# A change to a kernel

A Trainium2 kernel in Tile for eight cores. Each change is traced through the code before it is run; then its result is given, and at the end why.

## The inputs

From the reference program:

~~~python
kernel_name = 'mk_vit_tower_d1_tok_img1024_r4_e47d9e'
~~~

The reference program's inputs, by name, type and shape, before any split over the cores:

~~~text
x: bfloat16 [64, 3, 96, 96]
L0_tok_cls_token: bfloat16 [1, 1, 256]
L0_tok_cls_pos_embedding: bfloat16 [1, 1, 256]
L0_tok_ln1_g: bfloat16 [768]
L0_tok_ln1_b: bfloat16 [768]
L0_tok_W: bfloat16 [768, 256]
L0_tok_bias: bfloat16 [256]
L0_tok_ln2_g: bfloat16 [256]
L0_tok_ln2_b: bfloat16 [256]
L0_attn_Wqkv: bfloat16 [256, 768]
L0_attn_bqkv: bfloat16 [768]
L0_attn_Wout: bfloat16 [256, 256]
L0_attn_bout: bfloat16 [256]
L0_ffn_W1: bfloat16 [1024, 256]
L0_ffn_b1: bfloat16 [1024]
L0_ffn_W2: bfloat16 [256, 1024]
L0_ffn_b2: bfloat16 [256]
~~~

## The kernel

This version passes the check below.

~~~python
from contextlib import ExitStack
import numpy as np
import ml_dtypes
import concourse.bass as bass
import concourse.tile as tile
from concourse import mybir
from concourse.libnrt import PhysicalAddress
from concourse.replica_groups import get_dma_mask_from_physical
ACT = mybir.ActivationFunctionType
ALU = mybir.AluOpType
AX = mybir.AxisListType
F32 = mybir.dt.float32
BF = mybir.dt.bfloat16
EPS = 1e-5
MAGIC = 12582912.0
B, NT, D, NH = 8, 37, 256, 16
TOK = B * NT
TILES = [(0, 111), (111, 111), (222, 74)]
PAD = 27
def input_shard_spec():
    return {"x": (("core_a", "core_b", "hbm"), None, None, None)}
def _tables():
    f32 = np.float32
    om = 1.0 / (f32(10000.0) ** (np.arange(64, dtype=f32) / f32(63)))
    yy, xx = np.meshgrid(np.arange(6, dtype=f32), np.arange(6, dtype=f32), indexing="ij")
    yv = yy.reshape(-1)[:, None] * om[None]
    xv = xx.reshape(-1)[:, None] * om[None]
    pe = np.concatenate([np.sin(xv), np.cos(xv), np.sin(yv), np.cos(yv)], axis=1)
    pe37 = np.concatenate([np.zeros((1, 256)), pe], axis=0)
    inv = 1.0 / (f32(10000.0) ** (np.arange(0, 16, 2, dtype=f32) / f32(16)))
    fr = np.arange(37, dtype=f32)[:, None] * inv[None]
    emb = np.concatenate([fr, fr], axis=1)
    p = np.arange(128)
    cosT = np.cos(emb).T[p % 16]
    sinT = np.sin(emb).T[p % 16]
    hm = (p[:, None] // 16 == np.arange(8)[None]).astype(f32)
    pe111 = np.zeros((128, 256), f32)
    pe111[:111] = np.tile(pe37, (3, 1))
    nsel = -(p[:, None] == 1).astype(f32)
    cf = np.concatenate([cosT, sinT, hm, pe111, nsel], axis=1).astype(f32)
    cls = (np.arange(111) % 37 == 0).astype(f32)
    rows = np.zeros((128, 222), f32)
    rows[0, :111] = cls
    rows[1, :111] = cls
    rows[2, :111] = 1 - cls
    rows[0, 111:] = 1 - cls
    cb = np.concatenate([np.eye(128), rows, cosT, sinT], axis=1).astype(ml_dtypes.bfloat16)
    return cf, cb
def _phys_on_chip(arm, rank):
    want = arm.logical - arm.logical % 8 + rank
    base = arm.pa.phys - arm.pa.phys % 8
    for k in range(8):
        pa = PhysicalAddress.from_phys(base + k, arm.pa.node_id)
        if pa.to_logical() == want:
            return pa
    raise AssertionError
def kernel(tc, ins, outs):
    nc = tc.nc
    pe, ve, act, gp, sp = nc.tensor, nc.vector, nc.scalar, nc.gpsimd, nc.sync
    cf_np, cb_np = _tables()
    cf_d = nc.inline_tensor(cf_np, name="cf_table")
    cb_d = nc.inline_tensor(cb_np, name="cb_table")
    x, out = ins["x"], outs[0]
    A = lambda n: ins[n]
    out_rows = out[:, :, :].rearrange("b n d -> (b n) d")
    with (
        tc.sbuf_pool(name="sb", bufs=1) as sb,
        tc.psum_pool(name="pm", bufs=2) as pm,
        tc.psum_pool(name="pw", bufs=1) as pw,
        ExitStack() as phase,
    ):
        act.preload_act_table_set("natural_log_exp_and_others")
        def S(shape, dt, name):
            return sb.tile(shape, dt, name=name)
        def P(shape, dt=F32):
            return pm.tile(shape, dt, name="mm")
        def PW(shape, dt=F32):
            return pw.tile(shape, dt, name="pw")
        pE = phase.enter_context(tc.psum_pool(name="pE", bufs=5))
        ET = mybir.EngineType
        man = ExitStack()
        man.enter_context(tc.manual_schedule(engines={ET.PE, ET.DVE, ET.Activation, ET.Pool}))
        X = S([96, 3, 768], BF, "X")
        Xr = S([96, 3, 6, 128], BF, "Xr")
        Wt = S([128, 2, 3, 256], BF, "Wt")
        g1 = S([128, 2, 3], BF, "g1")
        bl1 = S([128, 2, 3], BF, "bl1")
        cb = S([128, cb_np.shape[1]], BF, "cb")
        cf = S([128, cf_np.shape[1]], F32, "cf")
        xv = x.rearrange("b c (t r) w -> c b t (r w)", r=8)
        onesb = S([128, 128], BF, "onesb")
        ve.memset(onesb[:], 1.0)
        sp.dma_start(out=Wt[:].rearrange("p t c d -> p t (c d)"), in_=A("L0_tok_W").rearrange("(t p c) d -> p t (c d)", p=128, c=3))
        act.dma_start(out=cb[:], in_=cb_d[:, :])
        sp.dma_start(out=X[:, 0, :], in_=xv[0])
        act.dma_start(out=X[:, 1, :], in_=xv[1])
        sp.dma_start(out=X[:, 2, :], in_=xv[2])
        gp.dma_start(out=g1[:], in_=A("L0_tok_ln1_g").rearrange("(t p c) -> p t c", p=128, c=3))
        gp.dma_start(out=bl1[:], in_=A("L0_tok_ln1_b").rearrange("(t p c) -> p t c", p=128, c=3))
        v3 = S([3, 256], BF, "v3")
        vecs = {n: S([1, 256], BF, "v" + n) for n in ("L0_tok_bias", "L0_tok_ln2_g", "L0_attn_bout", "L0_ffn_b2")}
        bq6 = S([6, 128], BF, "bq6")
        b1r = S([2, 1024], BF, "b1r")
        Wqkv = S([128, 2, 768], BF, "Wqkv")
        Wout = S([128, 2, 256], BF, "Wout")
        W1 = S([128, 8, 256], BF, "W1")
        W2 = S([128, 2, 1024], BF, "W2")
        row = lambda n: A(n).rearrange("(o d) -> o d", o=1)
        act.dma_start(out=vecs["L0_tok_bias"][:], in_=row("L0_tok_bias"))
        sp.dma_start(out=vecs["L0_tok_ln2_g"][:], in_=row("L0_tok_ln2_g"))
        gp.dma_start(out=v3[0:1, :], in_=A("L0_tok_cls_token").rearrange("a o d -> (a o) d"))
        gp.dma_start(out=v3[1:2, :], in_=A("L0_tok_cls_pos_embedding").rearrange("a o d -> (a o) d"))
        gp.dma_start(out=v3[2:3, :], in_=row("L0_tok_ln2_b"))
        gp.dma_start(out=bq6[:], in_=A("L0_attn_bqkv").rearrange("(o d) -> o d", d=128))
        act.dma_start(out=cf[:], in_=cf_d[:, :])
        sp.dma_start(out=Wqkv[:], in_=A("L0_attn_Wqkv").rearrange("(c p) d -> p c d", p=128))
        sp.dma_start(out=Wout[:], in_=A("L0_attn_Wout").rearrange("(c p) d -> p c d", p=128))
        gp.dma_start(out=vecs["L0_attn_bout"][:], in_=row("L0_attn_bout"))
        gp.dma_start(out=vecs["L0_ffn_b2"][:], in_=row("L0_ffn_b2"))
        sp.dma_start(out=W1[:], in_=A("L0_ffn_W1").rearrange("(c p) d -> p c d", p=128))
        sp.dma_start(out=W2[:], in_=A("L0_ffn_W2").rearrange("(c p) d -> p c d", p=128))
        for o_ in range(2):
            sp.dma_start(out=b1r[o_ : o_ + 1, :], in_=row("L0_ffn_b1"))
        ident = cb[:, 0:128]
        sel3 = cb[0:3, 128:239]
        selp = cb[0:1, 239:350]
        cosH, sinH = cb[:, 350:387], cb[:, 387:424]
        cosT, sinT, hm = cf[:, 0:37], cf[:, 37:74], cf[:, 74:82]
        peT = cf[0:111, 82:338]
        nsel = cf[0:2, 338:339]
        ones1 = onesb[0:1, 0:128]
        ones2 = onesb[0:2, 0:111]
        onesc = onesb[:, 0:1]
        epsc = S([128, 1], F32, "epsc")
        ve.memset(epsc[:], EPS)
        XP = TOK + 37
        xT = S([128, 6, XP], BF, "xT")
        xsq = S([128, 6, XP], BF, "xsq")
        ve.memset(xT[:].rearrange("p k (b n) -> p k b n", n=NT)[:, :, :, 0:1], 0.0)
        for t_ in (xT, xsq):
            ve.memset(t_[:, :, TOK:], 0.0)
        aT = S([128, 2, TOK + PAD], BF, "aT")
        qT = S([128, 2, TOK + PAD], BF, "qT")
        kT = S([128, 2, TOK + PAD], BF, "kT")
        for t_ in (aT, qT, kT):
            ve.memset(t_[:, :, TOK:], 0.0)
        km = S([128, 2, 8, TOK + PAD], BF, "km")
        ve.memset(km[:, :, :, TOK:], 0.0)
        onesF = S([128, 128], F32, "onesF")
        ve.memset(onesF[:], 1.0)
        NM = [S([128, 128], BF, f"nm{g}") for g in range(4)]
        for nm in NM:
            ve.memset(nm[:], 0.0)
        F16 = mybir.dt.float16
        m1536 = S([128, 1], F32, "m1536")
        ve.memset(m1536[:], -1536.0)
        mhalf = S([111, 1], F32, "mhalf")
        ve.memset(mhalf[:], -0.5)
        Wrot = S([128, 2, 512], BF, "Wrot")
        wv_ = Wqkv[:, :, 0:512].rearrange("p c (h d two) -> p c h d two", d=8, two=2)
        wr_ = Wrot[:].rearrange("p c (h two d) -> p c h two d", d=8, two=2)
        br4 = S([4, 128], BF, "br4")
        b4 = bq6[0:4, :].rearrange("p (h d two) -> p h d two", d=8, two=2)
        r4 = br4[:].rearrange("p (h two d) -> p h two d", d=8, two=2)
        sel = S([128, 16, 64], BF, "sel")
        Vb = S([128, B, 8, 34], BF, "Vb")
        PT = S([128, B, 8 * NT + PAD], BF, "PT")
        ident16 = S([128, 128], F16, "ident16")
        gp.memset(sel[:].bitcast(F32), 0.0)
        gp.tensor_copy(out=sel[:, :, 0:NT], in_=ident[:, 0:16].unsqueeze(2).to_broadcast([128, 16, NT]))
        gp.tensor_scalar(out=r4[:, :, 0, :], in0=b4[:, :, :, 1], scalar1=-1.0, scalar2=1.0, op0=ALU.mult, op1=ALU.mult)
        gp.tensor_copy(out=r4[:, :, 1, :], in_=b4[:, :, :, 0])
        for c in range(2):
            gp.tensor_scalar(out=wr_[:, c, :, 0, :], in0=wv_[:, c, :, :, 1], scalar1=-1.0, scalar2=1.0, op0=ALU.mult, op1=ALU.mult)
            gp.tensor_copy(out=wr_[:, c, :, 1, :], in_=wv_[:, c, :, :, 0])
        gp.memset(Vb[:].bitcast(F32), 0.0)
        for hh in range(2):
            gp.memset(Vb[64 * hh : 64 * hh + 37, :, :, 17 * hh + 16 : 17 * hh + 17], 1.0)
        gp.memset(PT[:, :, 8 * NT :], 1.0)
        gp.tensor_copy(out=ident16[:], in_=ident)
        land = [S([n, 7, 256], BF, f"land{i}") for i, (t0, n) in enumerate(TILES)]
        for l in land:
            gp.memset(l[:].bitcast(F32), 0.0)
        def warm(w_, k):
            for _ in range(k):
                pe.matmul(w_[:], lhsT=onesb[:], rhs=onesb[:, 0:1].to_broadcast([128, 512]), start=True, stop=True)
        warm(pE.tile([128, 512], F32, name="z"), 7)
        csp = PW([128, 256])
        for j in range(6):
            pe.matmul(csp[:], lhsT=g1[:, j % 2, j // 2 : j // 2 + 1].to_broadcast([128, 128]), rhs=Wt[:, j % 2, j // 2, :], start=(j == 0), stop=(j == 5))
        gU, gW = S([128, 6, 256], BF, "gU"), S([128, 6, 258], BF, "gW")
        ve.memset(gW[:, :, 256:257], 1.0)
        CSn = S([128, 256], BF, "CSn")
        act.activation(out=CSn[:], in_=csp[:], func=ACT.Copy, scale=-1.0 / 768.0)
        for c, js in enumerate(((0, 1, 2), (3, 4), (5,))):
            for j in js:
                ve.tensor_scalar(out=gU[:, j, :], in0=Wt[:, j % 2, j // 2, :], scalar1=g1[:, j % 2, j // 2 : j // 2 + 1], scalar2=None, op0=ALU.mult)
            ve.tensor_copy(out=Xr[:, c].rearrange("p w (r e) -> p w r e", r=8), in_=X[:, c, :].rearrange("p (r w e) -> p w r e", r=8, w=6))
        zps = []
        for c in range(3):
            ps = pE.tile([128, 6, 96], BF, name="z") if c == 2 else P([128, 6, 96], BF)
            for w in range(6):
                pe.transpose(ps[:, w, :], Xr[:, c, w], ident[0:96, 0:96])
            src = ps[:].rearrange("p w (b h t) -> p t b h w", b=8, h=6)
            dst = [xT[:, 2 * c + t, 0:TOK].rearrange("p (b n) -> p b n", n=NT)[:, :, 1:].rearrange("p b (h w) -> p b h w", h=6) for t in range(2)]
            act.copy(dst[0], src[:, 0])
            ve.tensor_tensor(out=gW[:, 2 * c : 2 * c + 2, 0:256], in0=gU[:, 2 * c : 2 * c + 2, :], in1=CSn[:].unsqueeze(1).to_broadcast([128, 2, 256]), op=ALU.add)
            ve.tensor_copy(out=dst[1], in_=src[:, 1])
        for c in range(3):
            act.activation(out=xsq[:, 2 * c, 0:TOK], in_=xT[:, 2 * c, 0:TOK], func=ACT.Square)
            ve.tensor_tensor(out=xsq[:, 2 * c + 1, 0:TOK], in0=xT[:, 2 * c + 1, 0:TOK], in1=xT[:, 2 * c + 1, 0:TOK], op=ALU.mult)
        zps = [pE.tile([128, 512], F32, name="z") for _ in range(3)]
        for c in range(3):
            for i, (t0, n) in enumerate(TILES):
                for j in (2 * c, 2 * c + 1):
                    pe.matmul(zps[i][0:111, 0:257], lhsT=xT[:, j, t0 : t0 + 111], rhs=gW[:, j, 0:257], start=(j == 0), stop=(j == 5))
        stp = P([111, 3])
        for i in range(3):
            for j in range(6):
                pe.matmul(stp[:, i : i + 1], lhsT=xsq[:, j, 111 * i : 111 * i + 111], rhs=onesc, start=(j == 0), stop=(j == 5))
        sums = S([111, 3], F32, "sums")
        for i in range(3):
            ve.tensor_copy(out=sums[:, i : i + 1], in_=zps[i][0:111, 256:257])
        musq = S([111, 3], F32, "musq")
        ve.scalar_tensor_tensor(out=musq[:], in0=sums[:], scalar=1.0 / 768.0**2, in1=sums[:], op0=ALU.mult, op1=ALU.mult)
        var1 = S([111, 3], F32, "var1")
        ve.scalar_tensor_tensor(out=var1[:], in0=stp[:], scalar=1.0 / 768.0, in1=musq[:], op0=ALU.mult, op1=ALU.subtract)
        lnv = S([111, 3], F32, "lnv")
        act.activation(out=lnv[:], in_=var1[:], func=ACT.Ln, bias=epsc[0:111, :])
        sd = S([111, 3], F32, "sd")
        act.activation(out=sd[:], in_=lnv[:], func=ACT.Exp, scale=0.5)
        e2 = S([111, 3], F32, "e2")
        ve.tensor_scalar(out=e2[:], in0=var1[:], scalar1=EPS, scalar2=EPS * EPS, op0=ALU.mult, op1=ALU.add)
        bw = PW([128, 256])
        for j in range(6):
            pe.matmul(bw[:], lhsT=bl1[:, j % 2, j // 2 : j // 2 + 1].to_broadcast([128, 128]), rhs=Wt[:, j % 2, j // 2, :], start=(j == 0), stop=False)
        pe.matmul(bw[:], lhsT=ones1, rhs=vecs["L0_tok_bias"][:], start=False, stop=True)
        bW = S([128, 256], F32, "bW")
        act.copy(bW[:], bw[:])
        adp = pE.tile([128, 512], F32, name="z")
        pe.matmul(adp[0:111, 0:256], lhsT=sel3, rhs=v3[:], start=True, stop=True)
        ADD = S([111, 256], F32, "ADD")
        ve.tensor_tensor(out=ADD[:], in0=adp[0:111, 0:256], in1=peT, op=ALU.add)
        tb_ = P([128, 16], BF)
        pe.transpose(tb_[:, 0:6], bq6[:], ident[0:6, 0:6])
        pe.transpose(tb_[:, 8:12], br4[:], ident[0:4, 0:4])
        bqc, brc = S([128, 6], F32, "bqc"), S([128, 4], F32, "brc")
        bvb = S([128, 2], BF, "bvb")
        ve.tensor_copy(out=bqc[:], in_=tb_[:, 0:6])
        ve.tensor_copy(out=brc[:], in_=tb_[:, 8:12])
        ve.tensor_copy(out=bvb[:], in_=tb_[:, 4:6])
        g2p = P([111, 256])
        pe.matmul(g2p[:], lhsT=selp, rhs=vecs["L0_tok_ln2_g"][:], start=True, stop=True)
        G2 = S([111, 256], F32, "G2")
        act.copy(G2[:], g2p[:])
        BO, B2 = S([111, 256], F32, "BO"), S([111, 256], F32, "B2")
        def rsqrt(out_, var, bias, n, tag):
            l = S([128, 1], F32, "ln" + tag)
            act.activation(out=l[0:n, :], in_=var, func=ACT.Ln, bias=bias)
            act.activation(out=out_, in_=l[0:n, :], func=ACT.Exp, scale=-0.5)
        def stats(src, n, tag):
            st = S([128, 6], F32, "st" + tag)
            ve.bn_stats(out=st[0:n, :], in_=src)
            mv = S([128, 2], F32, "mv" + tag)
            ve.bn_aggr(out=mv[0:n, :], in_=st[0:n, :])
            return mv
        TN = [n for _, n in TILES]
        tl = lambda w, dt, nm: [S([111, w], dt, f"{nm}{i}") for i in range(3)]
        ZS, U, H, AA, R2, R3, HB = tl(256, F32, "zs"), tl(256, F32, "u"), tl(256, F32, "h"), tl(256, BF, "a"), tl(1, F32, "r2"), tl(1, F32, "r3"), tl(256, F32, "hb")
        MV2, MV3 = {}, {}
        def f_zs(i):
            n = TN[i]
            ve.scalar_tensor_tensor(out=ZS[i][0:n, :], in0=bW[0:n, :], scalar=sd[0:n, i : i + 1], in1=zps[i][0:n, 0:256], op0=ALU.mult, op1=ALU.add)
        def f_s2(i):
            n = TN[i]
            MV2[i] = stats(ZS[i][0:n, :], n, f"b{i}")
            rsqrt(R2[i][0:n, :], MV2[i][0:n, 1:2], e2[0:n, i : i + 1], n, f"b{i}")
        def f_u(i):
            n = TN[i]
            ve.scalar_tensor_tensor(out=U[i][0:n, :], in0=ZS[i][0:n, :], scalar=MV2[i][0:n, 0:1], in1=G2[0:n, :], op0=ALU.subtract, op1=ALU.mult)
        def f_h(i):
            n = TN[i]
            ve.scalar_tensor_tensor(out=H[i][0:n, :], in0=U[i][0:n, :], scalar=R2[i][0:n, :], in1=ADD[0:n, :], op0=ALU.mult, op1=ALU.add)
        def f_hb(i):
            n = TN[i]
            gp.tensor_tensor(out=HB[i][0:n, :], in0=H[i][0:n, :], in1=BO[0:n, :], op=ALU.add)
        def f_s3(i):
            n = TN[i]
            MV3[i] = stats(H[i][0:n, :], n, f"c{i}")
            rsqrt(R3[i][0:n, :], MV3[i][0:n, 1:2], epsc[0:n, :], n, f"c{i}")
        def f_a(i):
            t0, n = TILES[i]
            ve.tensor_scalar(out=AA[i][0:n, :], in0=H[i][0:n, :], scalar1=MV3[i][0:n, 0:1], scalar2=R3[i][0:n, :], op0=ALU.subtract, op1=ALU.mult)
        def f_t(i):
            t0, n = TILES[i]
            ps = P([128, 2, 112], BF)
            for c in range(2):
                pe.transpose(ps[:, c, 0:n], AA[i][0:n, 128 * c : 128 * c + 128], ident[0:n, 0:n])
            act.copy(aT[:, :, t0 : t0 + n], ps[:, :, 0:n])
        AB = [S([128, 4], F32, f"ab{w}") for w in range(2)]
        WS, TH = [S([128, 1], F32, f"ws{w}") for w in range(2)], [S([128, 2], F32, f"th{w}") for w in range(2)]
        junk = S([128, 2048], BF, "junk")
        def w_abs(w, k):
            Wf = (W1, W2)[w][:].rearrange("p a b -> p (a b)")[:, 512 * k : 512 * k + 512]
            act.activation(out=junk[:, 512 * k : 512 * k + 512], in_=Wf, func=ACT.Abs, accum_out=AB[w][:, k : k + 1])
        TPW = {}
        def w_thr_pe(w):
            TPW[w] = PW([128, 4])
            pe.matmul(TPW[w][:], lhsT=onesF[:], rhs=AB[w][:], start=True, stop=True)
        def w_thr_ve(w):
            sm = S([128, 1], F32, f"sm{w}")
            ve.tensor_reduce(out=sm[:], in_=TPW[w][:], axis=AX.X, op=ALU.add)
            ve.tensor_scalar(out=WS[w][:], in0=sm[:], scalar1=1.0 / 262144.0, scalar2=EPS, op0=ALU.mult, op1=ALU.max)
            ve.tensor_scalar(out=TH[w][:, 0:1], in0=WS[w][:], scalar1=0.5, scalar2=None, op0=ALU.mult)
            ve.tensor_scalar(out=TH[w][:, 1:2], in0=WS[w][:], scalar1=-0.5, scalar2=None, op0=ALU.mult)
        def w_thr(w):
            w_thr_pe(w)
            w_thr_ve(w)
        ws1, ws2 = WS
        f_zs(0)
        f_zs(1)
        f_s2(0)
        f_s2(1)
        w_abs(0, 0)
        f_u(0)
        f_zs(2)
        bop = PW([111, 256])
        for c in range(2):
            pe.matmul(bop[:], lhsT=bvb[:, c : c + 1].to_broadcast([128, 111]), rhs=Wout[:, c, :], start=(c == 0), stop=False)
        pe.matmul(bop[:], lhsT=ones1[:, 0:111], rhs=vecs["L0_attn_bout"][:], start=False, stop=True)
        b2p = P([111, 256])
        pe.matmul(b2p[:], lhsT=ones1[:, 0:111], rhs=vecs["L0_ffn_b2"][:], start=True, stop=True)
        w_abs(0, 1)
        f_h(0)
        f_u(1)
        f_s2(2)
        w_abs(0, 2)
        f_s3(0)
        f_h(1)
        w_abs(0, 3)
        f_u(2)
        f_s3(1)
        act.copy(BO[:], bop[:])
        wz = pE.tile([128, 512], F32, name="z")
        warm(wz, 13)
        w_thr(0)
        f_a(0)
        f_t(0)
        act.copy(B2[:], b2p[:])
        f_h(2)
        f_a(1)
        f_s3(2)
        warm(wz, 2)
        f_t(1)
        w_abs(1, 0)
        f_a(2)
        warm(wz, 3)
        f_t(2)
        w_abs(1, 1)
        for i in range(3):
            f_hb(i)
        rws = S([128, 2], F32, "rws")
        for w in range(1):
            ve.reciprocal(out=rws[:, w : w + 1], in_=WS[w][:])
        b1f, b1h, b1t, b1p = S([2, 1024], F32, "b1f"), S([2, 1024], BF, "b1h"), S([2, 1024], F32, "b1t"), S([2, 1024], BF, "b1p")
        gp.tensor_scalar(out=b1f[:], in0=b1r[:], scalar1=rws[0:2, 0:1], scalar2=1.0, op0=ALU.mult, op1=ALU.mult)
        gp.tensor_copy(out=b1h[:], in_=b1f[:])
        TB = [S([128, 2048], BF, "T" + tag) for tag in "12"]
        TA = [[S([128, 1024], BF, f"t{q_}{tag}") for q_ in "ab"] for tag in "01"]
        def compare(half):
            Wf = W1[:].rearrange("p a b -> p (a b)")
            k_ = slice(1024 * half, 1024 * half + 1024)
            ta, tb = TA[half]
            ve.tensor_scalar(out=ta[:], in0=Wf[:, k_], scalar1=TH[0][:, 0:1], scalar2=None, op0=ALU.is_gt)
            ve.tensor_scalar(out=tb[:], in0=Wf[:, k_], scalar1=TH[0][:, 1:2], scalar2=None, op0=ALU.is_lt)
        def compare_end(half):
            ta, tb = TA[half]
            ve.tensor_tensor(out=TB[0][:, 1024 * half : 1024 * half + 1024], in0=ta[:], in1=tb[:], op=ALU.subtract)
        W2m = S([128, 2048], F32, "W2m")
        def round2(half):
            k_ = slice(1024 * half, 1024 * half + 1024)
            Wf = W2[:].rearrange("p a b -> p (a b)")
            gp.tensor_scalar(out=W2m[:, k_], in0=Wf[:, k_], scalar1=rws[:, 1:2], scalar2=MAGIC, op0=ALU.mult, op1=ALU.add)
            gp.tensor_scalar(out=W2m[:, k_], in0=W2m[:, k_], scalar1=MAGIC + 1.0, scalar2=MAGIC - 1.0, op0=ALU.min, op1=ALU.max)
            gp.tensor_scalar(out=TB[1][:, k_], in0=W2m[:, k_], scalar1=-MAGIC, scalar2=1.0, op0=ALU.add, op1=ALU.mult)
        T1T = S([128, 2, 1024], BF, "T1T")
        T2T = S([128, 8, 256], BF, "T2T")
        t1v = TB[0][:].rearrange("p (a b) -> p a b", a=8)
        t2v = TB[1][:].rearrange("p (a b) -> p a b", a=2)
        def turn1(a0, c):
            ps = P([128, 4, 128], BF)
            for a_ in range(4):
                pe.transpose(ps[:, a_, :], t1v[:, a0 + a_, 128 * c : 128 * c + 128], ident)
            act.copy(T1T[:, c, 128 * a0 : 128 * a0 + 512], ps[:].rearrange("p a b -> p (a b)"))
        def turn2(a_, k0):
            ps = P([128, 4, 128], BF)
            for k in range(4):
                pe.transpose(ps[:, k, :], t2v[:, a_, 128 * (k0 + k) : 128 * (k0 + k) + 128], ident)
            act.copy(T2T[:, k0 : k0 + 4, 128 * a_ : 128 * a_ + 128], ps[:])
        cosB, sinB = (t_.unsqueeze(1).to_broadcast([128, B, NT]) for t_ in (cosT, sinT))
        cosHB, sinHB = (t_.unsqueeze(1).to_broadcast([128, B, NT]) for t_ in (cosH, sinH))
        v_ = lambda T: T.rearrange("p (b n) -> p b n", n=NT)
        def qk_mm(which, c):
            col = 256 * which + 128 * c
            r_ = []
            for Wm in (Wqkv, Wrot):
                t_ = pE.tile([128, 512], F32, name="z")[:, 0:TOK]
                for kk in range(2):
                    pe.matmul(t_, lhsT=Wm[:, kk, col : col + 128], rhs=aT[:, kk, 0:TOK], start=(kk == 0), stop=(kk == 1))
                r_.append(t_)
            return r_
        def rope_evac(which, c):
            r_ = []
            for k, (src, bias) in enumerate(zip(qk[which, c], (bqc, brc))):
                t_ = S([128, TOK], BF, f"qb{which}{c}{k}")
                act.activation(out=t_[:], in_=src, func=ACT.Identity, bias=bias[:, 2 * which + c : 2 * which + c + 1])
                r_.append(t_)
            return r_
        def rope(which, c, src, dst):
            t1, t2 = S([128, TOK], BF, f"t1{which}{c}"), S([128, TOK], BF, f"t2{which}{c}")
            j = 2 * which + c
            if src is None:
                pq, pr = qk[which, c]
                ve.scalar_tensor_tensor(out=v_(t1[:]), in0=v_(pq), scalar=bqc[:, j : j + 1], in1=cosB, op0=ALU.add, op1=ALU.mult)
                ve.scalar_tensor_tensor(out=v_(t2[:]), in0=v_(pr), scalar=brc[:, j : j + 1], in1=sinB, op0=ALU.add, op1=ALU.mult)
            else:
                ve.tensor_tensor(out=v_(t1[:]), in0=v_(src[0][:]), in1=cosHB, op=ALU.mult)
                ve.tensor_tensor(out=v_(t2[:]), in0=v_(src[1][:]), in1=sinHB, op=ALU.mult)
            ve.tensor_tensor(out=dst[:, c, 0:TOK], in0=t1[:], in1=t2[:], op=ALU.add)
        qk = {}
        qk[1, 0] = qk_mm(1, 0)
        qk[1, 1] = qk_mm(1, 1)
        k1 = rope_evac(1, 1)
        rope(1, 0, None, kT)
        rope(1, 1, k1, kT)
        qk[0, 0] = qk_mm(0, 0)
        q0 = rope_evac(0, 0)
        qk[0, 1] = qk_mm(0, 1)
        q1 = rope_evac(0, 1)
        for v in range(8):
            o_, i_, s_ = km[:, :, v, 0:TOK], kT[:, :, 0:TOK], hm[:, v : v + 1]
            if v in (1, 3):
                act.activation(out=o_, in_=i_, func=ACT.Copy, scale=s_)
            elif v == 7:
                gp.tensor_scalar(out=o_, in0=i_, scalar1=s_, scalar2=1.0, op0=ALU.mult, op1=ALU.mult)
            else:
                ve.tensor_scalar(out=o_, in0=i_, scalar1=s_, scalar2=None, op0=ALU.mult)
        rope(0, 0, q0, qT)
        rope(0, 1, q1, qT)
        gp.tensor_tensor(out=b1t[:], in0=b1h[:], in1=nsel.to_broadcast([2, 1024]), op=ALU.mult)
        gp.tensor_tensor(out=b1p[:], in0=b1f[:], in1=b1t[:], op=ALU.add)
        def v_mm(b0):
            vp = P([128, 4, 128])
            for b in range(b0, b0 + 4):
                for hh in range(2):
                    for kk in range(2):
                        pe.matmul(vp[64 * hh : 64 * hh + 37, b - b0, :], lhsT=aT[:, kk, NT * b : NT * b + 37], rhs=Wqkv[:, kk, 512 + 128 * hh : 640 + 128 * hh], start=(kk == 0), stop=(kk == 1))
            return vp
        def v_copy(vp, b0, hh):
            act.copy(
                Vb[64 * hh : 64 * hh + 37, b0 : b0 + 4, :, 17 * hh : 17 * hh + 16],
                vp[64 * hh : 64 * hh + 37].rearrange("p b (h d) -> p b h d", d=16),
            )
        phase.close()
        pS = phase.enter_context(tc.psum_pool(name="pS", bufs=2, reuse_waits="tile"))
        pT = phase.enter_context(tc.psum_pool(name="pT", bufs=2, reuse_waits="tile"))
        pA = phase.enter_context(tc.psum_pool(name="pA", bufs=1, reuse_waits="tile"))
        atT = S([128, 2, TOK], BF, "atT")
        NMT, AT, AN = {}, {}, {}
        def score(g):
            for c in range(2):
                Sp = pS.tile([128, 512], F32, name="Sp")
                for i in range(2):
                    b = 2 * g + i
                    pe.matmul(Sp[64 * i : 64 * i + 64, 0:296], lhsT=qT[:, c, NT * b : NT * b + 64], rhs=km[:, c, :, NT * b : NT * b + 37], start=True, stop=True)
                ve.tensor_reduce(out=NM[g][:, 8 * c : 8 * c + 8], in_=Sp[:, 0:296].rearrange("p (h n) -> p h n", n=NT), axis=AX.X, op=ALU.max, negate=True)
        def turn_max(g):
            ps = PW([128, 128], BF)
            pe.transpose(ps[:], NM[g][:], ident)
            NMT[g] = S([128, 128], BF, f"nmT{g}")
            act.copy(NMT[g][:], ps[:])
        def scoreT(g, i):
            b = 2 * g + i
            st = pT.tile([128, 8, NT], F32, name="st")
            for c in range(2):
                for v in range(8):
                    pe.matmul(st[64 * c : 64 * c + 64, v, :], lhsT=sel[:, 8 * c + v, :], rhs=NMT[g][:, 64 * i : 64 * i + 37], start=True, stop=False)
                    pe.matmul(st[64 * c : 64 * c + 37, v, :], lhsT=km[:, c, v, NT * b : NT * b + 37], rhs=qT[:, c, NT * b : NT * b + 37], start=False, stop=True)
            act.activation(out=PT[:, b, 0:296], in_=st[:].rearrange("p h n -> p (h n)"), func=ACT.Exp, scale=0.25)
        def pv(g):
            at = pA.tile([128, 8, 34], F32, name="at")
            for i in range(2):
                b = 2 * g + i
                for v in range(8):
                    pe.matmul(at[64 * i : 64 * i + 64, v, :], lhsT=PT[:, b, NT * v : NT * v + 64], rhs=Vb[:, b, v, :], start=True, stop=True)
            AT[g] = at
        def norm(g):
            atv = AT[g][:].rearrange("p v (c e) -> p c v e", e=17)
            rc = S([128, 2, 8], F32, f"rc{g}")
            ve.reciprocal(out=rc[:].unsqueeze(3), in_=atv[:, :, :, 16:17])
            an = S([128, 2, 8, 16], BF, f"an{g}")
            ve.tensor_tensor(out=an[:], in0=atv[:, :, :, 0:16], in1=rc[:].unsqueeze(3).to_broadcast([128, 2, 8, 16]), op=ALU.mult)
            AN[g] = an
        def turn_out(g):
            ps = PW([128, 2, 128], BF)
            for c in range(2):
                pe.transpose(ps[:, c, :], AN[g][:, c].rearrange("p v e -> p (v e)"), ident)
            act.copy(
                atT[:, :, 74 * g : 74 * g + 74].rearrange("p c (i n) -> p c i n", n=NT),
                ps[:].rearrange("p c (i n) -> p c i n", i=2)[:, :, :, 0:37],
            )
        xqT = S([128, 2, TOK], BF, "xqT")
        H2, H2B, XN, XR, XQ, AM, R4 = tl(256, F32, "h2_"), tl(256, F32, "h2b"), tl(256, F32, "xn"), tl(256, F32, "xr"), tl(256, BF, "xq"), tl(4, F32, "am"), tl(1, F32, "r4")
        VE = tl(1, F32, "ve")
        OP, MV4 = {}, {}
        def proj(i):
            t0, n = TILES[i]
            op = (PW if i == 2 else P)([111, 256])
            for c in range(2):
                pe.matmul(op[0:n, :], lhsT=atT[:, c, t0 : t0 + n], rhs=Wout[:, c, :], start=(c == 0), stop=(c == 1))
            OP[i] = op
        def a_h(i):
            n = TN[i]
            ve.tensor_tensor(out=H2[i][0:n, :], in0=OP[i][0:n, :], in1=HB[i][0:n, :], op=ALU.add)
        def a_s(i):
            n = TN[i]
            MV4[i] = stats(H2[i][0:n, :], n, f"d{i}")
            if i == 0:
                rsqrt(R4[i][0:n, :], MV4[i][0:n, 1:2], epsc[0:n, :], n, f"d{i}")
            else:
                ve.tensor_scalar(out=VE[i][0:n, :], in0=MV4[i][0:n, 1:2], scalar1=EPS, scalar2=None, op0=ALU.add)
                gp.tensor_tensor(out=R4[i][0:n, :], in0=VE[i][0:n, :], in1=mhalf[0:n, :], op=ALU.pow)
            gp.tensor_tensor(out=H2B[i][0:n, :], in0=H2[i][0:n, :], in1=B2[0:n, :], op=ALU.add)
        def a_n(i):
            n = TN[i]
            am, xn = AM[i], XN[i]
            ve.tensor_scalar(out=xn[0:n, :], in0=H2[i][0:n, :], scalar1=MV4[i][0:n, 0:1], scalar2=R4[i][0:n, :], op0=ALU.subtract, op1=ALU.mult)
            ve.tensor_reduce(out=am[0:n, 0:1], in_=xn[0:n, :], axis=AX.X, op=ALU.max, apply_absolute_value=True)
        def a_m(i):
            n = TN[i]
            am = AM[i]
            ve.tensor_scalar(out=am[0:n, 1:2], in0=am[0:n, 0:1], scalar1=EPS, scalar2=1.0 / 127.0, op0=ALU.max, op1=ALU.mult)
        def a_r(i):
            n = TN[i]
            ve.reciprocal(out=AM[i][0:n, 2:3], in_=AM[i][0:n, 1:2])
        def a_q1(i):
            n = TN[i]
            ve.tensor_scalar(out=XR[i][0:n, :], in0=XN[i][0:n, :], scalar1=AM[i][0:n, 2:3], scalar2=MAGIC, op0=ALU.mult, op1=ALU.add)
        def a_q2(i):
            n = TN[i]
            ve.tensor_scalar(out=XQ[i][0:n, :], in0=XR[i][0:n, :], scalar1=MAGIC, scalar2=AM[i][0:n, 1:2], op0=ALU.subtract, op1=ALU.mult)
        w_abs(1, 2)
        score(0)
        w_abs(1, 3)
        score(1)
        turn_max(0)
        w_thr_pe(1)
        vps = [v_mm(0)]
        v_copy(vps[0], 0, 0)
        compare(0)
        w_thr_ve(1)
        ve.reciprocal(out=rws[:, 1:2], in_=WS[1][:])
        round2(0)
        round2(1)
        v_copy(vps[0], 0, 1)
        turn_max(1)
        vps.append(v_mm(4))
        scoreT(0, 0)
        scoreT(0, 1)
        compare_end(0)
        score(2)
        turn1(0, 0)
        pv(0)
        v_copy(vps[1], 4, 0)
        norm(0)
        turn_max(2)
        compare(1)
        v_copy(vps[1], 4, 1)
        scoreT(1, 0)
        scoreT(1, 1)
        score(3)
        compare_end(1)
        turn_out(0)
        turn1(0, 1)
        pv(1)
        norm(1)
        turn_max(3)
        scoreT(2, 0)
        scoreT(2, 1)
        turn_out(1)
        turn1(4, 0)
        proj(0)
        pv(2)
        a_h(0)
        a_s(0)
        norm(2)
        a_n(0)
        scoreT(3, 0)
        turn1(4, 1)
        a_m(0)
        a_r(0)
        scoreT(3, 1)
        act.preload_act_table_set("gelu_and_others")
        a_q1(0)
        turn_out(2)
        a_q2(0)
        proj(1)
        pv(3)
        a_h(1)
        a_s(1)
        norm(3)
        phase.close()
        pF = phase.enter_context(tc.psum_pool(name="pF", bufs=2, reuse_waits="tile"))
        pG = phase.enter_context(tc.psum_pool(name="pG", bufs=1, reuse_waits="tile"))
        def a_t(i):
            t0, n = TILES[i]
            ps = pG.tile([128, 2, 112], BF, name="xt")
            for c in range(2):
                pe.transpose(ps[:, c, 0:n], XQ[i][0:n, 128 * c : 128 * c + 128], ident[0:n, 0:n])
            act.copy(xqT[:, :, t0 : t0 + n], ps[:, :, 0:n])
        G, GS, GQ, GQT, GT, FP, O = tl(1024, BF, "g"), tl(6, F32, "gs"), tl(1024, F16, "gq"), [S([128, 8, 112], BF, f"gqT{i}") for i in range(3)], {}, {}, [S([n, 256], BF, f"o{i}") for i, (_, n) in enumerate(TILES)]
        def b_f1(i, k):
            t0, n = TILES[i]
            cols = slice(512 * k, 512 * k + 512)
            ps = pF.tile([111, 512], F32, name="f1")
            pe.matmul(ps[0:n, :], lhsT=ones2[:, 0:n], rhs=b1p[:, cols], start=True, stop=False)
            for c in range(2):
                pe.matmul(ps[0:n, :], lhsT=xqT[:, c, t0 : t0 + n], rhs=T1T[:, c, cols], start=False, stop=(c == 1))
            act.activation(out=G[i][0:n, cols], in_=ps[0:n, :], func=ACT.Gelu, scale=ws1[0:n, :])
        def b_red(i, k):
            n = TN[i]
            gs = GS[i]
            ve.tensor_reduce(out=gs[0:n, k : k + 1], in_=G[i][0:n, 512 * k : 512 * k + 512], axis=AX.X, op=ALU.max, apply_absolute_value=True)
            if k == 0:
                ve.tensor_scalar(out=gs[0:n, 2:3], in0=gs[0:n, 0:1], scalar1=EPS, scalar2=None, op0=ALU.max)
        def b_s1(i):
            n = TN[i]
            gs = GS[i]
            ve.tensor_scalar(out=gs[0:n, 3:4], in0=gs[0:n, 1:2], scalar1=gs[0:n, 2:3], scalar2=1.0 / 127.0, op0=ALU.max, op1=ALU.mult)
        def b_s2(i):
            n = TN[i]
            gs = GS[i]
            ve.reciprocal(out=gs[0:n, 4:5], in_=gs[0:n, 3:4])
        def b_q(i):
            n = TN[i]
            ve.tensor_scalar(out=GQ[i][0:n, :], in0=G[i][0:n, :], scalar1=GS[i][0:n, 4:5], scalar2=1536.0, op0=ALU.mult, op1=ALU.add)
        def b_t(i):
            n = TN[i]
            tp = pG.tile([128, 8, 112], F16, name="gt")
            for hc in range(8):
                pe.transpose(tp[:, hc, 0:n], GQ[i][0:n, 128 * hc : 128 * hc + 128], ident16[0:n, 0:n])
            GT[i] = tp
        def b_e(i):
            n = TN[i]
            act.activation(out=GQT[i][:, 0:4, 0:n], in_=GT[i][:, 0:4, 0:n], func=ACT.Identity, bias=m1536[:])
            ve.tensor_scalar(out=GQT[i][:, 4:8, 0:n], in0=GT[i][:, 4:8, 0:n], scalar1=1536.0, scalar2=None, op0=ALU.subtract)
        def b_s3(i):
            n = TN[i]
            ve.tensor_scalar(out=GS[i][0:n, 5:6], in0=GS[i][0:n, 3:4], scalar1=ws2[0:n, :], scalar2=None, op0=ALU.mult)
        def b_f2(i):
            n = TN[i]
            FP[i] = pG.tile([111, 256], F32, name="fp")
            for hc in range(8):
                pe.matmul(FP[i][0:n, :], lhsT=GQT[i][:, hc, 0:n], rhs=T2T[:, hc, :], start=(hc == 0), stop=(hc == 7))
        def b_o(i):
            t0, n = TILES[i]
            ve.scalar_tensor_tensor(out=O[i][:], in0=FP[i][0:n, :], scalar=GS[i][0:n, 5:6], in1=H2B[i][0:n, :], op0=ALU.mult, op1=ALU.add)
            sp.dma_start(out=out_rows[t0 : t0 + n, :], in_=O[i][:])
        a_t(0)
        b_f1(0, 0)
        b_f1(0, 1)
        a_n(1)
        a_m(1)
        a_r(1)
        a_q1(1)
        turn_out(3)
        a_q2(1)
        proj(2)
        b_red(0, 0)
        a_t(1)
        a_h(2)
        a_s(2)
        b_red(0, 1)
        turn2(0, 0)
        b_f1(1, 0)
        b_s1(0)
        turn2(0, 4)
        b_f1(1, 1)
        b_s2(0)
        b_q(0)
        a_n(2)
        a_m(2)
        a_r(2)
        b_t(0)
        turn2(1, 0)
        turn2(1, 4)
        a_q1(2)
        a_q2(2)
        b_red(1, 0)
        b_s3(0)
        b_e(0)
        a_t(2)
        b_red(1, 1)
        b_s1(1)
        b_f2(0)
        b_s2(1)
        b_q(1)
        b_f1(2, 0)
        b_f1(2, 1)
        b_o(0)
        b_t(1)
        b_s3(1)
        b_e(1)
        b_red(2, 0)
        b_f2(1)
        b_red(2, 1)
        b_s1(2)
        b_s3(2)
        b_s2(2)
        b_q(2)
        b_t(2)
        b_o(1)
        b_e(2)
        b_f2(2)
        b_o(2)
        man.close()
        with tc.collective(replica_groups=[list(range(8))], shared_outs=[l[:] for l in land], sems=3) as cc:
            for arm in tc.SwitchCoreId([mybir.EngineType.Pool], n=128):
                r = arm.logical % 8
                root = _phys_on_chip(arm, 0)
                if r == 0:
                    cc.wait_entry_barrier(synchronizes=[])
                    total = sum(bin(get_dma_mask_from_physical(_phys_on_chip(arm, s).phys, root.phys)).count("1") for s in range(1, 8))
                    for i in range(3):
                        cc.wait_inc(cc.sems[i], total, acquire=[land[i][:]])
                else:
                    for i in range(3):
                        cc.remote_dma(
                            land[i][:, r - 1, :], O[i][:], remote_sem=cc.sems[i], pid=root.pnc, routing_id=root.rid,
                            dma_engine_mask=get_dma_mask_from_physical(arm.pa.phys, root.phys),
                        )
        for i, (t0, n) in enumerate(TILES):
            dst = out_rows[TOK:, :].rearrange("(r m) d -> m r d", m=TOK)[t0 : t0 + n]
            sp.dma_start(out=dst, in_=land[i][:])
~~~

## The check

Each version is built for the chip and then run in the instruction-level simulator with its race detector on. The run must end, and the outputs must be finite and agree with the reference within bounds. A version can fail by a data race, a semaphore race, a deadlock, NaN or inf, wrong values, a read of memory that it has not written, or a refusal by the build. The simulator fills memory that was never written with NaN and refuses most reads of bytes that still belong to an earlier tile. Tile gives a tile its slot at its first write; tiles of one tag take their slots in the order in which the code first writes them, while other ready work may be reordered; a deadlock over slots is found when the kernel is built.

## Change 1, to the kernel above

~~~diff
--- before.py
+++ after.py
@@ -246,9 +246,6 @@
         pe.transpose(tb_[:, 8:12], br4[:], ident[0:4, 0:4])
         bqc, brc = S([128, 6], F32, "bqc"), S([128, 4], F32, "brc")
         bvb = S([128, 2], BF, "bvb")
-        ve.tensor_copy(out=bqc[:], in_=tb_[:, 0:6])
-        ve.tensor_copy(out=brc[:], in_=tb_[:, 8:12])
-        ve.tensor_copy(out=bvb[:], in_=tb_[:, 4:6])
         g2p = P([111, 256])
         pe.matmul(g2p[:], lhsT=selp, rhs=vecs["L0_tok_ln2_g"][:], start=True, stop=True)
         G2 = S([111, 256], F32, "G2")
@@ -317,11 +314,17 @@
             w_thr_pe(w)
             w_thr_ve(w)
         ws1, ws2 = WS
+        w_abs(0, 0)
+        w_abs(0, 1)
         f_zs(0)
         f_zs(1)
         f_s2(0)
         f_s2(1)
-        w_abs(0, 0)
+        w_abs(0, 2)
+        w_abs(0, 3)
+        ve.tensor_copy(out=bvb[:], in_=tb_[:, 4:6])
+        ve.tensor_copy(out=bqc[:], in_=tb_[:, 0:6])
+        ve.tensor_copy(out=brc[:], in_=tb_[:, 8:12])
         f_u(0)
         f_zs(2)
         bop = PW([111, 256])
@@ -330,33 +333,34 @@
         pe.matmul(bop[:], lhsT=ones1[:, 0:111], rhs=vecs["L0_attn_bout"][:], start=False, stop=True)
         b2p = P([111, 256])
         pe.matmul(b2p[:], lhsT=ones1[:, 0:111], rhs=vecs["L0_ffn_b2"][:], start=True, stop=True)
-        w_abs(0, 1)
         f_h(0)
         f_u(1)
         f_s2(2)
-        w_abs(0, 2)
         f_s3(0)
         f_h(1)
-        w_abs(0, 3)
         f_u(2)
         f_s3(1)
         act.copy(BO[:], bop[:])
         wz = pE.tile([128, 512], F32, name="z")
-        warm(wz, 13)
-        w_thr(0)
+        warm(wz, 12)
         f_a(0)
         f_t(0)
+        f_h(2)
         act.copy(B2[:], b2p[:])
-        f_h(2)
+        f_s3(2)
         f_a(1)
-        f_s3(2)
+        w_thr_pe(0)
+        warm(wz, 1)
+        f_t(1)
+        f_a(2)
+        w_abs(1, 0)
+        warm(wz, 4)
+        f_t(2)
         warm(wz, 2)
-        f_t(1)
-        w_abs(1, 0)
-        f_a(2)
-        warm(wz, 3)
-        f_t(2)
+        w_thr_ve(0)
         w_abs(1, 1)
+        w_abs(1, 2)
+        w_abs(1, 3)
         for i in range(3):
             f_hb(i)
         rws = S([128, 2], F32, "rws")
@@ -409,6 +413,18 @@
                     pe.matmul(t_, lhsT=Wm[:, kk, col : col + 128], rhs=aT[:, kk, 0:TOK], start=(kk == 0), stop=(kk == 1))
                 r_.append(t_)
             return r_
+        def v_mm(b0):
+            vp = P([128, 4, 128])
+            for b in range(b0, b0 + 4):
+                for hh in range(2):
+                    for kk in range(2):
+                        pe.matmul(vp[64 * hh : 64 * hh + 37, b - b0, :], lhsT=aT[:, kk, NT * b : NT * b + 37], rhs=Wqkv[:, kk, 512 + 128 * hh : 640 + 128 * hh], start=(kk == 0), stop=(kk == 1))
+            return vp
+        def v_copy(vp, b0, hh):
+            act.copy(
+                Vb[64 * hh : 64 * hh + 37, b0 : b0 + 4, :, 17 * hh : 17 * hh + 16],
+                vp[64 * hh : 64 * hh + 37].rearrange("p b (h d) -> p b h d", d=16),
+            )
         def rope_evac(which, c):
             r_ = []
             for k, (src, bias) in enumerate(zip(qk[which, c], (bqc, brc))):
@@ -437,6 +453,7 @@
         q0 = rope_evac(0, 0)
         qk[0, 1] = qk_mm(0, 1)
         q1 = rope_evac(0, 1)
+        vps = [v_mm(0), v_mm(4)]
         for v in range(8):
             o_, i_, s_ = km[:, :, v, 0:TOK], kT[:, :, 0:TOK], hm[:, v : v + 1]
             if v in (1, 3):
@@ -449,18 +466,6 @@
         rope(0, 1, q1, qT)
         gp.tensor_tensor(out=b1t[:], in0=b1h[:], in1=nsel.to_broadcast([2, 1024]), op=ALU.mult)
         gp.tensor_tensor(out=b1p[:], in0=b1f[:], in1=b1t[:], op=ALU.add)
-        def v_mm(b0):
-            vp = P([128, 4, 128])
-            for b in range(b0, b0 + 4):
-                for hh in range(2):
-                    for kk in range(2):
-                        pe.matmul(vp[64 * hh : 64 * hh + 37, b - b0, :], lhsT=aT[:, kk, NT * b : NT * b + 37], rhs=Wqkv[:, kk, 512 + 128 * hh : 640 + 128 * hh], start=(kk == 0), stop=(kk == 1))
-            return vp
-        def v_copy(vp, b0, hh):
-            act.copy(
-                Vb[64 * hh : 64 * hh + 37, b0 : b0 + 4, :, 17 * hh : 17 * hh + 16],
-                vp[64 * hh : 64 * hh + 37].rearrange("p b (h d) -> p b h d", d=16),
-            )
         phase.close()
         pS = phase.enter_context(tc.psum_pool(name="pS", bufs=2, reuse_waits="tile"))
         pT = phase.enter_context(tc.psum_pool(name="pT", bufs=2, reuse_waits="tile"))
@@ -549,33 +554,29 @@
         def a_q2(i):
             n = TN[i]
             ve.tensor_scalar(out=XQ[i][0:n, :], in0=XR[i][0:n, :], scalar1=MAGIC, scalar2=AM[i][0:n, 1:2], op0=ALU.subtract, op1=ALU.mult)
-        w_abs(1, 2)
+        v_copy(vps[0], 0, 0)
         score(0)
-        w_abs(1, 3)
         score(1)
         turn_max(0)
+        v_copy(vps[0], 0, 1)
+        compare(0)
+        turn_max(1)
+        scoreT(0, 0)
+        scoreT(0, 1)
         w_thr_pe(1)
-        vps = [v_mm(0)]
-        v_copy(vps[0], 0, 0)
-        compare(0)
+        v_copy(vps[1], 4, 0)
+        v_copy(vps[1], 4, 1)
+        compare_end(0)
+        score(2)
         w_thr_ve(1)
         ve.reciprocal(out=rws[:, 1:2], in_=WS[1][:])
         round2(0)
         round2(1)
-        v_copy(vps[0], 0, 1)
-        turn_max(1)
-        vps.append(v_mm(4))
-        scoreT(0, 0)
-        scoreT(0, 1)
-        compare_end(0)
-        score(2)
         turn1(0, 0)
         pv(0)
-        v_copy(vps[1], 4, 0)
         norm(0)
         turn_max(2)
         compare(1)
-        v_copy(vps[1], 4, 1)
         scoreT(1, 0)
         scoreT(1, 1)
         score(3)
@@ -589,26 +590,26 @@
         scoreT(2, 1)
         turn_out(1)
         turn1(4, 0)
+        pv(2)
         proj(0)
-        pv(2)
+        norm(2)
         a_h(0)
+        scoreT(3, 0)
         a_s(0)
-        norm(2)
+        turn_out(2)
+        scoreT(3, 1)
+        turn1(4, 1)
         a_n(0)
-        scoreT(3, 0)
-        turn1(4, 1)
+        act.preload_act_table_set("gelu_and_others")
+        pv(3)
+        norm(3)
         a_m(0)
+        proj(1)
         a_r(0)
-        scoreT(3, 1)
-        act.preload_act_table_set("gelu_and_others")
         a_q1(0)
-        turn_out(2)
+        a_h(1)
         a_q2(0)
-        proj(1)
-        pv(3)
-        a_h(1)
         a_s(1)
-        norm(3)
         phase.close()
         pF = phase.enter_context(tc.psum_pool(name="pF", bufs=2, reuse_waits="tile"))
         pG = phase.enter_context(tc.psum_pool(name="pG", bufs=1, reuse_waits="tile"))
@@ -665,62 +666,62 @@
         def b_o(i):
             t0, n = TILES[i]
             ve.scalar_tensor_tensor(out=O[i][:], in0=FP[i][0:n, :], scalar=GS[i][0:n, 5:6], in1=H2B[i][0:n, :], op0=ALU.mult, op1=ALU.add)
-            sp.dma_start(out=out_rows[t0 : t0 + n, :], in_=O[i][:])
+            act.dma_start(out=out_rows[t0 : t0 + n, :], in_=O[i][:])
+        turn_out(3)
         a_t(0)
         b_f1(0, 0)
-        b_f1(0, 1)
+        proj(2)
         a_n(1)
+        a_h(2)
         a_m(1)
+        a_s(2)
         a_r(1)
         a_q1(1)
-        turn_out(3)
+        b_f1(0, 1)
         a_q2(1)
-        proj(2)
         b_red(0, 0)
         a_t(1)
-        a_h(2)
-        a_s(2)
-        b_red(0, 1)
+        a_n(2)
         turn2(0, 0)
         b_f1(1, 0)
-        b_s1(0)
+        a_m(2)
+        b_red(0, 1)
+        a_r(2)
+        a_q1(2)
+        a_q2(2)
         turn2(0, 4)
         b_f1(1, 1)
+        b_s1(0)
+        a_t(2)
         b_s2(0)
         b_q(0)
-        a_n(2)
-        a_m(2)
-        a_r(2)
+        b_red(1, 0)
+        b_f1(2, 0)
         b_t(0)
+        b_f1(2, 1)
+        b_e(0)
         turn2(1, 0)
         turn2(1, 4)
-        a_q1(2)
-        a_q2(2)
-        b_red(1, 0)
-        b_s3(0)
-        b_e(0)
-        a_t(2)
         b_red(1, 1)
         b_s1(1)
-        b_f2(0)
+        b_s3(0)
         b_s2(1)
         b_q(1)
-        b_f1(2, 0)
-        b_f1(2, 1)
-        b_o(0)
+        b_f2(0)
         b_t(1)
-        b_s3(1)
+        b_red(2, 0)
         b_e(1)
-        b_red(2, 0)
-        b_f2(1)
         b_red(2, 1)
         b_s1(2)
-        b_s3(2)
+        b_s3(1)
         b_s2(2)
         b_q(2)
+        b_f2(1)
         b_t(2)
+        b_o(0)
+        b_e(2)
         b_o(1)
-        b_e(2)
+        b_s3(2)
         b_f2(2)
         b_o(2)
         man.close()
~~~

### Trace

1. Hunks in order.
 - The `bqc`, `brc`, `bvb` copies out of `tb_` (tag `mm`) move behind `f_s2(1)`.
 - `w_abs(0,*)` move earlier. `w_thr(0)` splits into `w_thr_pe(0)` (tag `pw`) and a later `w_thr_ve(0)`. Warm counts change, and `f_h(2)`, `f_s3(2)`, `f_a` and `f_t` shift. All of `w_abs(1,*)` go before `f_hb`.
 - `v_mm`/`v_copy` are defined earlier, and `vps = [v_mm(0), v_mm(4)]` runs before `km` is filled (two `mm` tiles).
 - The attention order changes: `w_thr_pe(1)` follows `turn_max(1)`, and `proj`, `pv`, `turn_out`, `norm` and the gelu preload move.
 - `b_o` stores through `act.dma_start`.
 - The last phase is reordered: `turn_out(3)`, `proj(2)`, `turn2`, and `b_f2(1)` now written before `b_o(0)` (tag `fp`, one slot).

2. Deferred `tb_` copies. The two `mm` slots go: c=0 transposes A, c=1 B, `stp` A, `tb_` B, `g2p` A, `b2p` B. Can `b2p` reach B before `tb_` is read? It must wait for the three copies. Those stand on DVE after `f_s2(1)` and need only the two transposes into `tb_`. `bop` reads `bvb` and is written after `ve.tensor_copy(out=bvb[:], in_=tb_[:, 4:6])`. DVE's earlier work, `f_zs` and `f_s2`, needs `sd`, `bW`, `zps` and `e2`, none of which comes from `bop` or `b2p`. `bqc` and `brc` are first read by the ropes, later still. Closed.

3. First-phase streams. ACT runs: G2 copy, `w_abs(0,0)`, `(0,1)`, rsqrt b0, b1, `w_abs(0,2)`, `(0,3)`, rsqrt b2, c0, c1, BO, `f_t(0)` copy, B2, rsqrt c2, `f_t(1)` copy, `w_abs(1,0)`, `f_t(2)` copy, the rest of `w_abs(1,*)`. DVE runs: s2(0), s2(1), copies, u0, zs2, h0, u1, s2(2), s3(0), h1, u2, s3(1), a0, h2, s3(2), a1, a2, `w_thr_ve(0)`. Does some wait point backward? `f_h(2)` needs `R2[2]` and `U[2]`, both earlier. `f_a(1)` needs rsqrt c1, which is before BO. ACT's c2 needs DVE's s3(2), which waits for nothing that ACT does after c2. No cycle.

4. PE in that stretch: `bop`, `b2p`, 12 warms, `f_t(0)`, `w_thr_pe(0)`, 1 warm, `f_t(1)`, 4 warms, `f_t(2)`, 2 warms. `f_t(0)` takes A after the G2 copy; `f_t(1)` takes B after the B2 copy, which ACT issues before c2; `f_t(2)` takes A after the `f_t(0)` copy. `TPW[0]` needs the one `pw` slot, freed by the BO copy. Its reader `w_thr_ve(0)` precedes the next `pw` tile, `turn_max(0)`. `WS[0]` is written before `ve.reciprocal(out=rws[:, w : w + 1], ...)` and `TH[0]` before `compare(0)`. All 19 warms stay in `wz`, ahead of the `qk` tiles. Closed.

5. `vps` early. `v_mm(0)` takes B after the `f_t(1)` copy and `v_mm(4)` takes A after the `f_t(2)` copy. `pm` is opened outside `phase`, so `phase.close()` does not end these tiles. Each is 4*128*4 = 2048 bytes, one bank. Does each `start` clear another group's partial sum? The Trainium skill's PSUM page says a starting matmul clears bits over the bank and quadrants, not data. Here kk=0 and kk=1 are adjacent, so every group is complete before the next starts. `aT` columns up to 295 are filled by `f_t(2)`. The `v_copy` reads name only partitions 0–36 and 64–100, all written. `Vb` is cleared on Pool beforehand, and all four copies are written before `pv(0)`.

6. `pw` in the attention phase: tm0, tm1, TPW1, tm2, to0, tm3, to1, to2, to3, proj2. TPW1 is read by `w_thr_ve(1)` on DVE after `compare_end(0)` and score(2)'s reductions. score(2)'s matmuls follow `w_thr_pe(1)` on PE and need only `pS` slots whose reductions are earlier on DVE. tm2 waits for `w_thr_ve(1)`, which needs nothing from tm2. `AB[1]` is complete on ACT before any `v_copy`. Closed.

7. `mm` next: turn1(0,0) B, (0,1) A, (4,0) B, proj0 A, turn1(4,1) B, proj1 A, turn2(0,0) B, turn2(0,4) A, turn2(1,0) B, turn2(1,4) A. proj1 waits for `a_h(0)`; turn2(0,4) waits for `a_h(1)`. Both readers are earlier in the code. turn1(0,*) read half 0 after `compare_end(0)`, and turn1(4,*) half 1 after `compare_end(1)`.

8. Do the projections read written columns? proj(0) reads 0–110, covered by turn_out(0), (1). proj(1) reads 111–221, covered by turn_out(1), (2). proj(2) reads 222–295, from `turn_out(3)`, now the first call of the last phase. `pv(3)` needs the single `pA` slot, freed by `norm(2)`; `norm(3)` is on DVE after `a_n(0)`, whose `R4[0]` comes from ACT after exp(3,0). That exp needs PE's scoreT(3,0), issued before `pv(3)`. No loop.

9. Activation tables. The last Exp/Ln users are `a_s(0)` and scoreT(3,1), both before `act.preload_act_table_set("gelu_and_others")`. `a_s(1)` and `a_s(2)` take the Pool `pow` branch. Closed.

10. Last phase, `xt` and `f1`. `a_t(0)` needs `XQ[0]` from `a_q2(0)`, written before the phase. DVE's `a_h(2)` waits for proj(2), behind `b_f1(0,0)`, which needs `xqT` tile 0 and `T1T` columns 0–511; both exist. `a_t(2)` follows `a_q2(2)`. `b_f1(2,1)` stands behind `b_t(0)`, which needs `b_q(0)`; that depends on gelu of tile 0 only, done earlier on ACT. Nothing circular.

11. The `fp` slot. The code now writes `b_f2(1)`, `b_t(2)`, `b_o(0)`, `b_e(2)`, `b_o(1)`. `FP[1]` needs the slot that `FP[0]` holds until `b_o(0)`, later in the text. Is that a deadlock? PE stops at `b_f2(1)`, with `b_t(2)` behind it. DVE before `b_o(0)` runs b_e(1), b_red(2,1), b_s1(2), b_s3(1), b_s2(2), b_q(2). `b_e(1)` needs `b_t(1)`, ahead of `b_f2(1)` on PE; `b_q(2)` needs gelu of tile 2, from PE work also ahead. `b_o(0)` needs `FP[0]`, `GS[0]` column 5 from `b_s3(0)`, and `H2B[0]`. DVE therefore reaches `b_o(0)` and frees the slot. `b_e(2)`, which does need `b_t(2)`, stands after `b_o(0)`. The reverse order would have closed a cycle. `FP[2]` then waits for `b_o(1)`, written before `b_f2(2)`. The first writes of `fp` still go 0, 1, 2.

12. The ACT store. ACT order is act part of b_e(1), store 0, act part of b_e(2), store 1, store 2. For its data store 0 waits only for `b_o(0)`, which step 11 shows independent of b_e(2). Store 1 waits for `b_o(1)`, behind DVE's `b_e(2)`, which does not need the store. ACT may issue plain DMAs; source, destination and dtypes are as before.

13. `gt`: `b_t(1)` follows both halves of `b_e(0)`, `b_t(2)` both of `b_e(1)`. `b_f2(0)` needs all of `T2T`; turn2(1,*) are copied on ACT after `b_e(0)` and before `b_e(1)`, and PE issues them before `b_f2(0)`. `TB[1]` comes from `round2`, on Pool after `rws[:, 1:2]`. `GS` columns 2, 3, 4 and 5 each precede their readers for i = 0, 1, 2.

14. Weighing: no arithmetic changed, no tile grew, and every moved read still has its writer ahead of it. The riskiest place is `FP[1]` waiting on a release written later. It is closed by `b_o(0)` standing before `b_e(2)` on DVE, with its inputs ready before PE blocks. What remains is whether the builder accepts that order under the manual schedule; releases depend on accessors, so it should. The forecast is a pass, with a slot deadlock as the residual risk.

Verdict before the run: it passes the check (chance of passing: 83 in 100).

### Result

The version passed the check.

## Why change 1 passed

A near version deadlocked:

~~~text
concourse.bass_interp.DeadlockException: Deadlock detected!
Tile mm_447 (needed by I-448, InstMatmult from kernel.py::295) is waiting for a slot of tag 'mm' (without tag= or offset=, a tile's tag is its name) of pool 'pm' (bufs=2); all of that tag's slots are held by mm_338, mm_405.
If the tiles on a line above must be live at the same time, raise bufs= for their tag or give some of them another tag.
Core 0, ins I-449, InstMatmult from kernel.py::295 deadlocked waiting for instruction I-448, InstMatmult from kernel.py::295 to start in instruction I-449
[cut]
~~~

From that version to this one:

~~~diff
--- before.py
+++ after.py
@@ -324,4 +324,6 @@
         w_abs(0, 3)
         ve.tensor_copy(out=bvb[:], in_=tb_[:, 4:6])
+        ve.tensor_copy(out=bqc[:], in_=tb_[:, 0:6])
+        ve.tensor_copy(out=brc[:], in_=tb_[:, 8:12])
         f_u(0)
         f_zs(2)
@@ -356,6 +358,4 @@
         f_t(2)
         warm(wz, 2)
-        ve.tensor_copy(out=bqc[:], in_=tb_[:, 0:6])
-        ve.tensor_copy(out=brc[:], in_=tb_[:, 8:12])
         w_thr_ve(0)
         w_abs(1, 1)
~~~

The placement most at risk is that of the late reads of `tb_`, tag `mm`, two slots. In this version `ve.tensor_copy(out=bqc[:], in_=tb_[:, 0:6])` and the `brc` copy stand right after the `bvb` copy, before `f_u(0)`. They need only the two transposes into `tb_` and follow DVE work that no later `mm` tile gates, so the slot is freed early.

The near version put both copies after `f_t(2)` and `warm(wz, 2)`, so on DVE they followed `f_a(2)`. The message names `kernel.py::295`, which by the diff's hunk numbers is `pe.transpose` in `f_t`; I-448 and I-449 fit its two trips. The names fit one running count of tiles and instructions: counted through the near version's code with `tb_` at 338, `b2p` falls at 405, the tile of `f_t(0)` at 447 and its two transposes at 448 and 449. The waiting mm_447 is thus the tile of `f_t(0)`, and mm_338 and mm_405 are `tb_` and `b2p`.

The cycle follows. `f_t(0)` needs a slot. `b2p` is released by `act.copy(B2[:], b2p[:])`, which on ACT follows the copy inside `f_t(0)`. `tb_` would be released by copies behind `f_a(2)`, which needs the rsqrt of `f_s3(2)`, on ACT behind that B2 copy. The deciding rule, from the message and the code's order: a tile waits while every slot of its tag is held, and when the release of each of those slots is queued behind that tile's own dependents, none ever comes.

On a chip. No chip run of this version is shown, and a pass in the simulator leaves that open.

The trace in hindsight. The forecast was right. Step 2 decided it: the copies need only the two transposes and depend on nothing later.

Its waiter is wrong. Step 2 says of `b2p` "It must wait for the three copies". In the near run `b2p` holds a slot while `tb_` still holds the other, so it took the slot that the G2 copy had freed, and `f_t(0)` is the tile that needs a further slot.

Step 4 is false in the same way: "`f_t(0)` takes A after the G2 copy". In the near version that copy does not suffice: both slots are held, by `tb_` and `b2p`. The fixed A/B alternation in steps 2, 4, 5 and 7 was a guess.

The pass settles the doubts over the `fp` slot in step 11 and the builder's acceptance in step 14.

To carry over. When reads of a PSUM tile are moved later in a manually ordered kernel, list every tile alive in that tag and, where they hold all its slots, check that at least one release is not queued behind work that depends on the next tile of the tag. Do not assume that slots alternate.
